# A change to a kernel

A Trainium2 kernel in raw Bass. Each change is traced through the code before it is run; then its result is given, and at the end why.

## The inputs

From the reference program:

~~~python
kernel_name = 'mk_adaln_d2_jaxref_r8_89d2e4'
~~~

The reference program's inputs, by name, type and shape:

~~~text
L0_attn_inputs: float32 [1, 2048, 128]
L0_attn_WQ: float32 [128, 128]
L0_attn_WK: float32 [128, 128]
L0_attn_WV: float32 [128, 128]
L0_ffn_Wr: float32 [128, 16]
L0_ffn_br: float32 [16]
L0_ffn_W1: float32 [16, 128, 512]
L0_ffn_b1: float32 [16, 512]
L0_ffn_W2: float32 [16, 512, 128]
L0_ffn_b2: float32 [16, 128]
L0_c: float32 [1, 128]
L0_wmod: float32 [128, 768]
L1_attn_W_qkvb: float32 [3088, 128]
L1_attn_W_o: float32 [128, 1024]
L1_attn_ln_g: float32 [128]
L1_attn_ln_b: float32 [128]
L1_ffn_gate_w: float32 [128, 16]
L1_ffn_gate_b: float32 [16]
L1_ffn_w1: float32 [16, 128, 176]
L1_ffn_b1: float32 [16, 176]
L1_ffn_w3: float32 [16, 128, 176]
L1_ffn_b3: float32 [16, 176]
L1_ffn_w2: float32 [16, 176, 128]
L1_ffn_b2: float32 [16, 128]
L1_ffn_sw1: float32 [128, 352]
L1_ffn_sb1: float32 [352]
L1_ffn_sw3: float32 [128, 352]
L1_ffn_sb3: float32 [352]
L1_ffn_sw2: float32 [352, 128]
L1_ffn_sb2: float32 [128]
L1_c: float32 [1, 128]
L1_wmod: float32 [128, 768]
~~~

## The kernel

This version passes the check below. Parts that the changes do not touch are left out, as marked.

~~~python
from contextlib import ExitStack
import concourse.bass as bass
from concourse import mybir
ALU = mybir.AluOpType
ACT = mybir.ActivationFunctionType
AX_X = mybir.AxisListType.X
F32 = mybir.dt.float32
BF16 = mybir.dt.bfloat16
I32 = mybir.dt.int32
U32 = mybir.dt.uint32
P = 128
EPS = 1e-5
def after(eng, sem, n):
    if isinstance(n, int) and n <= 0:
        return
    eng.wait_ge(sem, n)
def settle(eng, passed):
    eng.sem_inc(passed, 1)
def run_tiles(eng, n, unroll, work):
    deepest = max(lag for lag, _ in work)
    head = (-(-deepest // unroll) + 1) * unroll
    for s in range(head):
        for lag, stage in work:
            if 0 <= s - lag:
                stage(s - lag, (s - lag) % unroll, (s - lag) // unroll)
    with eng.Fori(head // unroll, n // unroll) as j:
        for u in range(unroll):
            for lag, stage in work:
                stage(unroll * j + (u - lag), (u - lag) % unroll, j + (u - lag) // unroll)
    for s in range(n, n + deepest):
        for lag, stage in work:
            if s - lag < n:
                stage(s - lag, (s - lag) % unroll, (s - lag) // unroll)
def build(nc, x, WQ, WK, WV, Wr0, br0, W1, b1, W2, b2, c01, wmod0, wmod1,
          WqkvbT, WoT, ln_g, ln_b, Wr1, br1, w1, b1e, w3, b3e, w2, b2e,
          sw1, sb1, sw3, sb3, sw2, sb2, out):
    T, D = x.shape
    NT = T // P
    E = Wr0.shape[1]
    H0 = W1.shape[2]
    C0 = H0 // P
    H1 = w1.shape[2]
    K1 = H1 // 2
# ... lines 44 to 51 left out
    TOPK = 2
    NB = 8
    SLOTS = -(-(TOPK * T // P + E - 1) // NB) * NB
# ... lines 55 to 63 left out
    with ExitStack() as ctx:
        def sb(name, shape, dt=F32):
            return ctx.enter_context(nc.sbuf_tensor(name, shape, dt))
        def sem(name):
            return ctx.enter_context(nc.semaphore(name))
# ... lines 69 to 72 left out
        W1s = big[:, 0:E * H0]
        W2s = big[:, E * H0:2 * E * H0]
        o13, o2, ob = 0, 2 * E * H1, 2 * E * H1 + 2 * E * D
        w13s = big[:, o13:o13 + 2 * E * H1]
        w2s = big[0:K1, o2:o2 + 2 * E * D]
        bias_big = sb("bias_big", [P, E * H0])
        b2B = sb("b2B", [P, E * D])
# ... lines 80 to 92 left out
        before = sb("before", [P, P], BF16)
# ... lines 94 to 104 left out
        gB = sb("gB", [P, 2, 2, D])
# ... lines 106 to 110 left out
        gates = sb("gates", [P, 2, NT, 2])
# ... lines 112 to 139 left out
        yg = [big[:, ob + 2 * D * b:ob + 2 * D * (b + 1)] for b in range(4)]
# ... lines 141 to 152 left out
        ld_w0, ld_w1, ld_l1 = sem("ld_experts0"), sem("ld_experts1"), sem("ld_layer1")
# ... lines 154 to 166 left out
                "normed": sem(name + "_normed"),
            }
        def ln_measure(dve, n, src, t, b):
            settle(dve, passed)
            dve.bn_stats(n["stats"][:, b % 2, :], src).then_inc(n["moments"], 1)
            dve.wait_ge(n["moments"], 2 * t + 1)
            settle(dve, passed)
            dve.bn_aggr(n["mv"][:, b, :], n["stats"][:, b % 2, :]).then_inc(n["moments"], 1)
        def ln_deviation(act, n, t, b):
            act.wait_ge(n["moments"], 2 * t + 2)
            act.activation(n["r"][:, b, 0:1], n["mv"][:, b, 1:2], ACT.Ln, bias=eps[:, :]).then_inc(n["rstd"], 1)
            act.wait_ge(n["rstd"], 2 * t + 1)
            act.activation(n["r"][:, b, 1:2], n["r"][:, b, 0:1], ACT.Exp, scale=-0.5).then_inc(n["rstd"], 1)
        def ln_scale(dve, n, src, t, b):
            dve.wait_ge(n["rstd"], 2 * t + 2)
            dve.tensor_scalar(n["xn"][b], src, n["mv"][:, b, 0:1], n["r"][:, b, 1:2],
                              ALU.subtract, ALU.mult).then_inc(n["normed"], 1)
        PICK, RANK, GATE = 10, 4, 4
# ... lines 185 to 206 left out
                "picked": sem(n + "picked"),
                "exps": sem(n + "exps"),
                "rank": sem(n + "rank"),
                "placed": sem(n + "placed"),
# ... lines 211 to 217 left out
        def pe_transpose(pe, r, t, b):
            pe.wait_ge(r["ln"]["normed"], t + 1)
            after(pe, r["h"], t)
            pe.transpose(r["xT_ps"], r["ln"]["xn"][b], ident[:, :]).then_inc(r["xT"], 1)
        def act_modulate(act, r, t, b):
            act.wait_ge(r["xT"], t + 1)
            after(act, r["logits"], t - 1)
            act.activation(r["hb"][:, b % 2, :], r["xT_ps"], ACT.Identity,
                           bias=r["ss"][0], scale=r["ss"][1]).then_inc(r["h"], 1)
        def pe_logits(pe, r, t, b):
            pe.wait_ge(r["h"], t + 1)
            pe.matmul(r["logits_ps"][:, b % 2, :], r["hb"][:, b % 2, :], Wr[:, r["layer"], :],
                      start=True, stop=True).then_inc(r["logits"], 1)
        def dve_pick(dve, r, t, b, q):
# ... lines 232 to 264 left out
        def act_exps(act, r, t, b, q):
            if b % 2 == 0:
                return
            h, g = b // 2, 2 * q + b // 2
            act.wait_ge(r["picked"], PICK * g + 7)
            after(act, r["gated"], GATE * (g - 1))
            act.activation(r["ex"][:, h, :], r["dx"][:, h, :], ACT.Exp).then_inc(r["exps"], 1)
        def pe_rank(pe, r, t, b, q):
            if b % 2 == 0:
                return
            h, g = b // 2, 2 * q + b // 2
            pe.wait_ge(r["picked"], PICK * (g + 1))
            after(pe, r["placed"], RANK * (g - 1) + 2)
            for i in range(2):
                o = r["rank_ps"][:, i, :]
                pe.matmul(o, before[:, :], r["pick"][:, h, i, :], start=True, stop=False)
                if i:
                    pe.matmul(o, ones[:, :], r["pick"][:, h, 0, :], start=False, stop=False)
                pe.matmul(o, ones[:, :], macc[:, r["layer"], 0, :], start=False, stop=False)
                last = pe.matmul(o, ones[:, :], macc[:, r["layer"], 1, :], start=False, stop=True)
            last.then_inc(r["rank"], 1)
        def dve_place(dve, r, t, b, q):
# ... lines 287 to 293 left out
            dve.tensor_tensor(macc[:, r["layer"], :, :], macc[:, r["layer"], :, :], r["pick"][:, h, :, :],
                              ALU.add).then_inc(r["placed"], 1)
            dve.wait_ge(r["placed"], k + 1)
            dve.tensor_tensor(r["sel"][:, h, :, :, :], r["hot"][:, h, :, :, :],
                              r["rk"][:, h, :, :].unsqueeze(2).to_broadcast([P, 2, 2, E]),
                              ALU.mult).then_inc(r["placed"], 1)
# ... lines 300 to 302 left out
            dve.wait_ge(r["placed"], k + 3)
            dve.reduce_sum(r["pf"][:, h, :], r["sel"][:, h, :, :, :].rearrange("p i k e -> p (i k) e"),
                           AX_X).then_inc(r["placed"], 1)
# ... lines 306 to 308 left out
            dve.wait_ge(r["placed"], k + 4)
            dve.tensor_scalar(r["at"][:, h, :], r["pf"][:, h, :], 1.0, None, ALU.mult).then_inc(r["gated"], 1)
            dve.wait_ge(r["gated"], GATE * g + 2)
            dve.tensor_tensor(gates[:, r["layer"], bass.ds(t - 1, 2), :],
                              r["ex"][:, h, 2 * E:2 * E + 4].rearrange("p (i k) -> p i k", i=2),
                              r["se"][:, h, 1, :].unsqueeze(2).to_broadcast([P, 2, 2]),
                              ALU.mult).then_inc(r["gated"], 1)
        def pool_double(pool, r, t, b):
            pool.wait_ge(r["ln"]["normed"], t + 1)
            settle(pool, passed)
            pool.tensor_copy(rows[:, b, 1, 0:D], rows[:, b, 0, 0:D]).then_inc(r["doubled"], 1)
            pool.tensor_copy(rows[:, b, :, D:RW].rearrange("p k a -> p (k a)").bitcast(I32),
                             result_row[:, bass.ds(t, 1), :].rearrange("p a k -> p (a k)")).then_inc(r["doubled"], 1)
        def pool_send(pool, r, t, b, q):
            if b % 2 == 0:
                return
            h, g = b // 2, 2 * q + b // 2
            pool.wait_ge(r["gated"], GATE * g + 3)
            pool.wait_ge(r["doubled"], 2 * t + 2)
            settle(pool, passed)
            for i in range(2):
                for k in range(TOPK):
                    c = 2 * i + k
                    pool.indirect_dma_start(xs[r["layer"]], bass.IndirectOffsetOnAxis(r["at"][:, h, c:c + 1], 0),
                                            rows[:, b - 1 + i, k, :], None).then_inc(r["sent"][h], 16)
        outgoing = [rows[:, b, 0, 0:D] for b in range(4)]
        ln1, ln2, ln3, ln4, ln5 = (layer_norm(f"ln{k}", outgoing if k in (2, 5) else None) for k in range(1, 6))
        small = [bank[:, 6, 2 * E * i:2 * E * (i + 1)].rearrange("p (i e) -> p i e", i=2) for i in range(2)]
        router0 = router(0, ln2, (mcol[:, 0, 2:3], mcol[:, 0, 3:4]), *small,
                         bank[:, 5, 0:P])
        router1 = router(1, ln5, (mcol[:, 1, 2:3], mcol[:, 1, 3:4]), *small,
# ... lines 340 to 343 left out
        routers = [router0, router1]
# ... lines 345 to 353 left out
        e_x = [sem(f"e_x{b}") for b in range(NB)]
        e_y = [sem(f"e_y{b}") for b in range(NB)]
        e_xT, e_xTc, e_h, e_hb, e_hT, e_hTc, e_o, e_yo = (
# ... lines 357 to 363 stand in the diff
        DS = 9
        d_eb = sem("d_exp_beta")
        d_e, d_f, d_qk, d_sum = sem("d_exp"), sem("d_feature"), sem("d_qk"), sem("d_sums")
# ... lines 367 to 369 left out
        g_x, g_st = sem("g_x"), sem("g_stored")
        g_g = [sem(f"g_results{b}") for b in range(4)]
        def zero_rows(eng, l, first, count):
            eng.wait_ge(t_ready, l + 1)
            with eng.Fori(0, count // 4) as j:
                n = [eng.value_load(tbl[0:1, bass.ds(4 * j + (first + i + 2 * P), 1)], min_val=0, max_val=T)
                     for i in range(4)]
# ... lines 377 to 382 stand in the diff
            return xres[:, bass.ds(t * D, D)]
        block = ctx.enter_context(nc.Block())
        @block.sync
        def _(sp):
            sp.dma_start(cT[:, :], c01).then_inc(ld_c, 16)
            sp.dma_start(xres[:, :].rearrange("p (t d) -> p t d", d=D),
                         x.rearrange("(t p) d -> p t d", p=P)).then_inc(ld_x, 16)
            sp.dma_start(wmod[:, 0, :], wmod0).then_inc(ld_c, 16)
            sp.dma_start(wmod[:, 1, :], wmod1).then_inc(ld_c, 16)
            for k, w in enumerate((WQ, WK, WV)):
                sp.dma_start(Wa[:, k, :], w).then_inc(ld_attn, 16)
            for k, (w, b) in enumerate(((Wr0, br0), (Wr1, br1))):
                sp.dma_start(Wr[:, k, :], w).then_inc(ld_router, 16)
                sp.dma_start(brB[:, k, :], all_row(b, E)).then_inc(ld_router, 16)
            sp.dma_start(W1s.rearrange("p (e h) -> p e h", e=E), W1.rearrange("e d h -> d e h")).then_inc(ld_w0, 16)
            sp.dma_start(W2s.rearrange("p (e c d) -> p e c d", e=E, c=C0),
                         W2.rearrange("e (c p) d -> p e c d", p=P)).then_inc(ld_w0, 16)
            sp.dma_start(bias_big[:, :], all_row(b1.rearrange("e h -> (e h)"), E * H0)).then_inc(ld_w0, 16)
            sp.dma_start(b2B[:, :], all_row(b2.rearrange("e d -> (e d)"), E * D)).then_inc(ld_w0, 16)
            sp.dma_start(Wqkvb[:, :], WqkvbT).then_inc(ld_l1, 16)
            sp.dma_start(Wo[:, :, :], WoT.rearrange("(c p) d -> p c d", p=P)).then_inc(ld_l1, 16)
            for k, w in enumerate((ln_g, ln_b)):
                sp.dma_start(lnB[:, k, :], all_row(w, D)).then_inc(ld_l1, 16)
            for k, (w, b) in enumerate(((sw1, sb1), (sw3, sb3))):
                sp.dma_start(sw13[:, k, :], w).then_inc(ld_l1, 16)
                for c, (a, m) in enumerate(SC):
                    sp.dma_start(sb13[0:m, k, c:c + 1], b[a:a + m].rearrange("(p a) -> p a", a=1)).then_inc(ld_l1, 16)
            for c, (a, m) in enumerate(SC):
                sp.dma_start(sw2s[0:m, c, :], sw2[a:a + m, :]).then_inc(ld_l1, 16)
            sp.dma_start(sb2r[:, :], sb2.rearrange("(a n) -> a n", a=1)).then_inc(ld_l1, 16)
            sp.wait_ge(s_consts, 2)
            for l in range(2):
# ... lines 415 to 421 stand in the diff
                def load(t, b, q):
                    row = sp.value_load(tbl[0:1, bass.ds(t, 1)], min_val=0, max_val=ROWS - P)
                    if l or not (isinstance(t, int) and t < NB):
                        sp.wait_ge(e_xT, l * SLOTS + t - NB + 1)
                        settle(sp, passed)
                        sp.wait_ge(e_y[b], 16 * (l * (SLOTS // NB) + q))
                        settle(sp, passed)
                    sp.dma_start(xg[b], xs[l][bass.ds(row, P), :]).then_inc(e_x[b], 16)
# ... lines 430 to 435 stand in the diff
                        settle(sp, passed)
                    sp.dma_start(yg[b], ys[l].rearrange("(n k) d -> n (k d)", k=TOPK)[bass.ds(t * P, P), :]
                                 ).then_inc((d_g, g_g)[l][b], 16)
                    if l and (not isinstance(t, int) or t >= 3):
                        put(t - 3)
                def put(t):
# ... lines 442 to 448 stand in the diff
            sp.wait_ge(g_st, 16 * NT)
        @block.gpsimd
        def _(pool):
# ... lines 452 to 460 left out
            pool.iota(result_row[:, :, :], [[TOPK * P, NT], [1, TOPK]], base=0, channel_multiplier=TOPK)
# ... lines 462 to 482 left out
            def window(t, b, q):
# ... lines 484 to 486 left out
                pool.tensor_copy(hwin[:, b, :], hT[:, bass.ds(t * P, P)]).then_inc(a_win, 1)
            run_tiles(pool, NT, 2, [(2, window)])
            pool.wait_ge(a_kv, NT - 1)
            pool.tensor_copy(hwin[:, 0, 0:2 * BAND], hT[:, T:T + 2 * BAND]).then_inc(a_win, 1)
            def scale_w2(t, b, q):
# ... lines 492 to 501 stand in the diff
                    settle(pool, passed)
                    pool.indirect_dma_start(ys[l], bass.IndirectOffsetOnAxis(xg[b][:, D:RW].bitcast(I32), 0), yo[b], None,
# ... lines 504 to 509 stand in the diff
            def residual(t, b, q):
                pool.wait_ge(ln4["normed"], t + 1)
                pool.tensor_tensor(ya[b], ln4["xn"][b], lnG[:, 0, :], ALU.mult).then_inc(d_y, 1)
                pool.wait_ge(d_y, 3 * t + 1)
# ... lines 514 to 523 stand in the diff
            run_tiles(pool, SLOTS, NB, [(4, scatter_results(1))])
        @block.scalar
        def _(act):
            act.preload_act_table_set("natural_log_exp_and_others")
            act.wait_ge(ld_c, 48)
            act.activation(sc[:, 0, :], cT[:, :], ACT.Exp, scale=-1.0).then_inc(s_silu_act, 1)
            act.wait_ge(s_consts, 3)
            act.wait_ge(s_mod_ready, 1)
            def hidden(t, b, q):
                act.wait_ge(a_xT, t + 1)
                act.activation(hT[:, bass.ds(t * P + BAND, P)], bank[:, b, 0:P], ACT.Identity,
                               bias=mcol[:, 0, 0:1], scale=mcol[:, 0, 1:2],
                               accum_out=hsum[:, bass.ds(t, 1)]).then_inc(a_h, 1)
            def keys(t, b, q):
                act.wait_ge(a_kv, t + 1)
                act.copy(kT[:, bass.ds(t * P + BAND, P)], bank[:, 2 + b, 0:P]).then_inc(a_k, 1)
# ... lines 540 to 556 left out
            run_tiles(act, NT, 4, [(0, queries), (4, lambda t, b, q: act_modulate(act, router0, t, b)), (1, exps),
                                   (2, probs), (3, lambda t, b, q: ln_deviation(act, ln2, t, b)),
                                   (4, lambda t, b, q: act_exps(act, router0, t, b, q))])
            def tokens(l, scale_shift):
                def stage(t, b, q):
                    act.wait_ge(e_xT, l * SLOTS + t + 1)
                    after(act, e_h, l * SLOTS + t - 1)
                    act.activation(xgT[b % 2], bank[:, ends[b % 2], 0:P], ACT.Identity,
                                   bias=scale_shift[0], scale=scale_shift[1]).then_inc(e_xTc, 1)
                return stage
            def relu(t, b, q):
                act.wait_ge(e_hT, t + 1)
                after(act, e_o, t - 1)
# ... lines 570 to 593 stand in the diff
                                   ACT.Relu, scale=-1.0).then_inc(d_e, 1)
# ... lines 595 to 600 stand in the diff
                act.wait_ge(d_eb, 3 * t + 2)
                after(act, d_sum, DS * (t - 1) + 7)
                act.activation(eb[:, 2:4, :], eb[:, 0:2, :], ACT.Exp, scale=-1.0).then_inc(d_eb, 1)
            def values_turned(t, b, q):
                after(act, d_o, t)
                for k in range(2):
                    act.wait_ge(d_vT, 2 * t + k + 1)
                    act.copy(vT[:, k * 512:(k + 1) * 512], bank[:, 4 + k, :]).then_inc(d_vTc, 1)
            def keep(t, b, q):
# ... lines 610 to 621 stand in the diff
                    act.wait_ge(f_h, 2 * (len(SC) * t + c) + 1)
                    after(act, f_g, len(SC) * t)
                    act.activation(shT[c][0:m, :], bank[0:m, c, :], ACT.Silu,
                                   bias=sb13[0:m, 0, c:c + 1]).then_inc(f_a, 1)
            run_tiles(act, T // 512, 1, [(0, shared_silu)])
            def silu(t, b, q):
                act.wait_ge(e_hb, SLOTS + t + 1)
                act.wait_ge(e_hT, SLOTS + t - 1)
                act.activation(act1[b % 2], hb[b % 2][:, 0:H1], ACT.Silu).then_inc(e_silu, 1)
            def act_turned(t, b, q):
                act.wait_ge(e_hT, SLOTS + t + 1)
                act.wait_ge(e_o, SLOTS + t - 1)
                act.copy(hbT[b % 2][0:K1, 0:2 * P], bank[0:K1, 3 + b % 2, 0:2 * P]).then_inc(e_hTc, 1)
            run_tiles(act, SLOTS, NB, [(2, silu), (3, act_turned), (0, tokens(1, router1["ss"]))])
        @block.vector
        def _(dve):
            steps = [0]
            def link(ins):
                steps[0] += 1
                ins.then_inc(s_silu, 1)
                dve.wait_ge(s_silu, steps[0])
# ... lines 643 to 646 left out
            dve.tensor_copy(siluB[:, :, :], sc[:, 3, :].unsqueeze(2).to_broadcast([P, 2, P])).then_inc(s_mod_used, 1)
# ... lines 648 to 660 left out
            dve.tensor_tensor(Wa[:, 2, :], Wa[:, 2, :], gB[:, 0, 0, :], ALU.mult).then_inc(s_mod_ready, 1)
            dve.wait_ge(ld_x, 16)
            dve.wait_ge(s_consts, 3)
            def values(t, b, q):
                dve.wait_ge(a_kv, t + 1)
                dve.tensor_copy(V[:, bass.ds(t * D, D)], bank[:, 4 + b, 0:D]).then_inc(a_v, 1)
            run_tiles(dve, NT, 2, [(1, lambda t, b, q: ln_scale(dve, ln1, xt(t), t, b)), (4, values),
                                   (0, lambda t, b, q: ln_measure(dve, ln1, xt(t), t, b))])
            dve.wait_ge(a_kv, NT + 1)
            dve.tensor_copy(V[0:2 * BAND, NT * D:(NT + 1) * D], bank[0:2 * BAND, 4, 0:D]).then_inc(a_v, 1)
            dve.wait_ge(a_h, NT)
            dve.reduce_sum(st6[:, 0, 0:1], hsum[:, :], AX_X).then_inc(a_hs, 1)
            dve.wait_ge(a_hs, 1)
            dve.tensor_copy(hsumB[:, :], st6[:, 0, 0:1].to_broadcast([P, P])).then_inc(a_hs, 1)
# ... lines 675 to 677 left out
            def masked(t, b, q):
# ... lines 679 to 681 left out
                dve.tensor_tensor_reduce(sm[:, b % 2, :], bank[:, 1 + b % 2, 0:WIN], band[:, :],
                                         float(D) ** -0.5, 0.0, ALU.mult, ALU.max, st6[:, 0, b:b + 1]).then_inc(b_sm, 1)
                dve.wait_ge(b_sm, t + 1)
                dve.tensor_scalar(st6[:, 1, b:b + 1], st6[:, 0, b:b + 1], -1.0, None, ALU.mult).then_inc(b_nm, 1)
            def excess(t, b, q):
# ... lines 687 to 689 left out
                dve.scalar_tensor_tensor(st6[:, 4, b:b + 1], st6[:, 3, b:b + 1], float(T - WIN), st6[:, 2, b:b + 1],
                                         ALU.mult, ALU.add).then_inc(b_pp, 1)
                dve.wait_ge(b_pp, 3 * t + 2)
                dve.reciprocal(st6[:, 5, b:b + 1], st6[:, 4, b:b + 1]).then_inc(b_pp, 1)
            def attended(t, b, q):
                dve.wait_ge(b_o, t + 1)
                dve.wait_ge(b_pp, 3 * t + 3)
                dve.scalar_tensor_tensor(ao[:, :], vtot[:, :], st6[:, 3, b:b + 1], bank[:, 4, 0:D],
                                         ALU.mult, ALU.add).then_inc(b_ao, 1)
                dve.wait_ge(b_ao, t + 1)
                dve.scalar_tensor_tensor(xt(t), ao[:, :], st6[:, 5, b:b + 1], xt(t), ALU.mult, ALU.add).then_inc(b_x, 1)
            def measure2(t, b, q):
                dve.wait_ge(b_x, t + 1)
                ln_measure(dve, ln2, xt(t), t, b)
            def norm2(t, b, q):
                wait_rows_sent(dve, router0, t, b)
                ln_scale(dve, ln2, xt(t), t, b)
            run_tiles(dve, NT, 4, [(4, norm2), (2, excess), (1, masked), (3, attended),
                                   (4, lambda t, b, q: dve_pick(dve, router0, t, b, q)), (3, measure2),
                                   (4, lambda t, b, q: dve_place(dve, router0, t, b, q))])
            link(dve.tensor_tensor(b2B[:, :].rearrange("p (e d) -> p e d", e=E), b2B[:, :].rearrange("p (e d) -> p e d", e=E),
                                   gB[:, 0, 1, :].unsqueeze(1).to_broadcast([P, E, D]), ALU.mult))
            def slot_table(l):
                r = routers[l]
                k0 = 11 * l
                def step(k, ins):
                    ins.then_inc(t_dve, 1)
                    dve.wait_ge(t_dve, k0 + k)
                dve.wait_ge(t_cnt, l + 1)
                step(1, dve.tensor_scalar(tiles_int[:, 0, :], bank[0:E, 0, 0:P], float(P - 1), None, ALU.add))
# ... lines 720 to 724 left out
                step(6, dve.tensor_tensor(cumt[:, 2, :], cumt[:, 0, :], cumt[:, 1, :], ALU.mult))
                step(7, dve.reduce_sum(sl[:, 0:1], cumt[:, 1, :], AX_X))
                step(8, dve.reduce_max(sl[:, 1:2], cumt[:, 2, :], AX_X))
                step(9, dve.tensor_scalar(sl[:, 2:3], sl[:, 1:2], slot_id[:, :], -float(P), ALU.subtract, ALU.mult))
# ... lines 729 to 737 left out
            def biased(l, width):
                def stage(t, b, q):
                    e = expert_of(dve, t)
                    dve.wait_ge(e_h, l * SLOTS + t + 1)
                    after(dve, e_hT, t - 1) if l == 0 else after(dve, e_act, t - 1)
                    dve.tensor_tensor(hb[b % 2][:, 0:width], bank[:, 1 + b % 2, 0:width],
                                      bias_big[:, bass.ds(e * width, width)], ALU.add).then_inc(e_hb, 1)
                return stage
            def result(l):
                def stage(t, b, q):
                    e = expert_of(dve, t)
                    dve.wait_ge(e_o, l * SLOTS + t + 1)
                    if l or not (isinstance(t, int) and t < NB):
                        dve.wait_ge(e_y[b], 16 * (l * (SLOTS // NB) + q))
                    dve.tensor_tensor(yo[b], bank[:, 5 + b % 2, 0:D], b2B[:, bass.ds(e * D, D)],
                                      ALU.add).then_inc(e_yo, 1)
                return stage
            dve.wait_ge(ld_w0, 64)
            run_tiles(dve, SLOTS, NB, [(1, biased(0, H0)), (3, result(0))])
            dve.wait_ge(ld_l1, 16 * (4 + 2 * (1 + len(SC)) + len(SC) + 1))
            for k in range(2):
                link(dve.tensor_tensor(lnG[:, k, :], lnB[:, k, :], gB[:, 1, 0, :], ALU.mult))
# ... lines 760 to 774 stand in the diff
                    dve.scalar_tensor_tensor(ef[:, k * HD:(k + 1) * HD],
                                             bank[:, 2 * k:2 * k + 2, :].rearrange("p a n -> p (a n)"), 0.0,
                                             ef[:, k * HD:(k + 1) * HD], ALU.max, ALU.add).then_inc(d_f, 1)
                return stage
            def feature_sums(t, b, q):
                dve.wait_ge(d_f, 2 * t + 2)
                dve.reduce_sum(qk_sums[:, :, :], ef.rearrange("p (k h d) -> p k h d", k=2, h=NH), AX_X).then_inc(d_sum, 1)
            def coefficients(t, b, q):
# ... lines 783 to 786 left out
                dve.tensor_tensor(sums[:, 1, :], qk_sums[:, 0, :], qk_sums[:, 1, :], ALU.mult).then_inc(d_sum, 1)
# ... lines 788 to 794 left out
                dve.scalar_tensor_tensor(sums[:, 4, :], sums[:, 0, :], float(DH) ** -0.5, sums[:, 3, :],
                                         ALU.mult, ALU.mult).then_inc(d_sum, 1)
                dve.wait_ge(d_sum, k0 + 6)
                dve.tensor_tensor(sums[:, 5, :], sums[:, 4, :], eb[:, 2, :], ALU.mult).then_inc(d_sum, 1)
            def weighted(t, b, q):
                k0 = DS * t
                dve.wait_ge(d_sum, k0 + 7)
                dve.wait_ge(d_v, t + 1)
                after(dve, d_vT, 2 * t)
                for k in range(2):
                    n = NH // 2
                    dve.tensor_tensor(vc[:, k * 512:(k + 1) * 512].rearrange("p (h d) -> p h d", h=n),
                                      bank[:, 4 + k, :].rearrange("p (h d) -> p h d", h=n),
                                      sums[:, 5, k * n:(k + 1) * n].unsqueeze(2).to_broadcast([P, n, DH]),
                                      ALU.mult).then_inc(d_sum, 1)
            def measure4(t, b, q):
                dve.wait_ge(d_o, t + 1)
                ln_measure(dve, ln4, attn1, t, b)
            def scale4(t, b, q):
                after(dve, d_y, 3 * (t - 2) + 1)
                ln_scale(dve, ln4, attn1, t, b)
            def measure5(t, b, q):
                dve.wait_ge(d_y, 3 * t + 3)
                ln_measure(dve, ln5, xt(t), t, b)
            def norm5(t, b, q):
# ... lines 820 to 830 stand in the diff
                    dve.wait_ge(f_h, 2 * (len(SC) * t + c) + 2)
                    dve.wait_ge(f_a, len(SC) * t + c + 1)
                    after(dve, f_o, t)
                    dve.scalar_tensor_tensor(shT[len(SC) + c][0:m, :], bank[0:m, 3 + c, :], sb13[0:m, 1, c:c + 1],
                                             shT[c][0:m, :], ALU.add, ALU.mult).then_inc(f_g, 1)
                dve.wait_ge(f_o, t + 1)
                xi = xres[:, bass.ds(t * 512, 512)]
                dve.tensor_tensor(xi, xi, bank[:, 6, :], ALU.add).then_inc(f_x, 1)
            run_tiles(dve, T // 512, 1, [(0, shared)])
# ... lines 840 to 850 stand in the diff
            pe.wait_ge(ld_c, 48)
            for l in range(2):
                for k in range(2):
# ... lines 854 to 863 left out
            def turn(t, b, q):
                pe.wait_ge(ln1["normed"], t + 1)
# ... lines 866 to 875 left out
            pe.wait_ge(a_win, NT + 1)
            pe.wait_ge(a_v, NT - 1)
# ... lines 878 to 881 left out
            pe.wait_ge(a_k, NT)
            pe.wait_ge(a_v, NT + 1)
# ... lines 884 to 910 left out
            def slot_counts(l):
                r = routers[l]
                pe.wait_ge(r["placed"], RANK * (NT // 2))
# ... lines 914 to 927 left out
            def slot_turn(l):
                def stage(t, b, q):
                    pe.wait_ge(e_x[b], 16 * (l * (SLOTS // NB) + q + 1))
                    after(pe, e_xTc, l * SLOTS + t - 1)
                    pe.transpose(bank[:, ends[b % 2], 0:P], xg[b][:, 0:D], ident[:, :]).then_inc(e_xT, 1)
                return stage
            def slot_hidden(l, w, width):
                def stage(t, b, q):
                    e = expert_of(t)
                    pe.wait_ge(e_xTc, l * SLOTS + t + 1)
                    after(pe, e_hb, l * SLOTS + t - 1)
                    pe.matmul(bank[:, 1 + b % 2, 0:width], xgT[b % 2], w[:, bass.ds(e * width, width)],
                              start=True, stop=True).then_inc(e_h, 1)
                return stage
            def slot_turn_hidden(t, b, q):
# ... lines 943 to 947 left out
            def slot_out(t, b, q):
                e = expert_of(t)
                pe.wait_ge(e_hTc, t + 1)
                after(pe, e_yo, t - 1)
                for c in range(C0):
                    last = pe.matmul(bank[:, 5 + b % 2, 0:D], hbT[b % 2][:, c * P:(c + 1) * P],
                                     W2s[:, bass.ds(e * H0 + c * D, D)], start=(c == 0), stop=(c == C0 - 1))
# ... lines 955 to 962 stand in the diff
                pe.wait_ge(ln3["normed"], t + 1)
                after(pe, d_h, t)
                after(pe, d_eb, 3 * t)
                pe.transpose(turned1, ln3["xn"][b], ident[:, :]).then_inc(d_xT, 1)
            def project(k, s):
                def stage(t, b, q):
                    pe.wait_ge(d_h, t + 1)
                    after(pe, d_f, 2 * (t - 1) + k + 1) if k < 2 else after(pe, d_vTc, 2 * t)
                    for i in range(2):
                        last = pe.matmul(bank[:, 2 * k + i, :], h3T[b], Wqkvb[:, k * HD + i * 512:k * HD + (i + 1) * 512],
                                         start=True, stop=True)
                    last.then_inc(s, 1)
                return stage
            def project_beta(t, b, q):
                pe.matmul(beta, h3T[b], Wqkvb[:, 3 * HD:3 * HD + NH], start=True, stop=True).then_inc(d_b, 1)
            def turn_values(t, b, q):
                pe.wait_ge(d_sum, DS * (t + 1))
                for k in range(2):
                    for c in range(4):
                        last = pe.transpose(bank[:, 4 + k, c * P:(c + 1) * P], vc[:, (4 * k + c) * P:(4 * k + c + 1) * P],
                                            ident[:, :])
# ... lines 984 to 1001 stand in the diff
                for c, (a, m) in enumerate(SC):
                    after(pe, f_g, len(SC) * t)
                    for k in range(2):
                        pe.matmul(bank[0:m, 3 * k + c, :], sw13[:, k, a:a + m], hT[:, bass.ds(t * 512, 512)],
                                  start=True, stop=True).then_inc(f_h, 1)
            def shared_out(t, b, q):
                pe.wait_ge(f_g, len(SC) * (t + 1))
                after(pe, f_x, t)
                for i in range(4):
                    o = bank[:, 6, i * D:(i + 1) * D]
                    pe.matmul(o, onerow[:, :], sb2r[:, :], start=True, stop=False)
                    for c, (a, m) in enumerate(SC):
# ... lines 1014 to 1018 left out
            def slot_turn_act(t, b, q):
                pe.wait_ge(e_act, t + 1)
                after(pe, e_hTc, SLOTS + t - 1)
                for c in range(2):
                    last = pe.transpose(bank[0:K1, 3 + b % 2, c * P:(c + 1) * P], act1[b % 2][:, c * K1:(c + 1) * K1],
                                        ident[:, :])
                last.then_inc(e_hT, 1)
            def slot_out1(t, b, q):
                e = expert_of(t)
                pe.wait_ge(e_hTc, SLOTS + t + 1)
                after(pe, e_yo, SLOTS + t - 1)
                for c in range(2):
# ... lines 1031 to 1040 stand in the diff
    from concourse.bass_utils import run_bass_kernel_spmd
    a = {k: np.ascontiguousarray(v) for k, v in inputs.items()}
    T, D = a["L0_attn_inputs"].shape[1:]
    NH, DH = 16, 64
# ... lines 1045 to 1070 left out
~~~

## The check

Each version is built for the chip and then run in the instruction-level simulator with its race detector on. The run must end, and the outputs must be finite and agree with the reference within bounds. A version can fail by a data race, a semaphore race, a deadlock, NaN or inf, wrong values, a read of memory that it has not written, or a refusal by the build. The simulator fills memory that was never written with NaN and refuses most reads of bytes that still belong to an earlier tile.

## Change 1, to the kernel above

~~~diff
--- before.py
+++ after.py
@@ -357,7 +357,7 @@
             sem("e_xT"), sem("e_xTc"), sem("e_hidden"), sem("e_hb"), sem("e_hT"), sem("e_hTc"),
             sem("e_out"), sem("e_yo"))
         e_silu, e_act = sem("e_silu"), sem("e_act")
-        d_x = sem("d_x")
+        d_x, d_gy = sem("d_x"), sem("d_gated_results")
         d_g = [sem(f"d_results{b}") for b in range(4)]
         w2_scaled, w2_steps = sem("w2_scaled"), sem("w2_steps")
         d_xT, d_h, d_q, d_k, d_v, d_b = sem("d_xT"), sem("d_h"), sem("d_q"), sem("d_k"), sem("d_v"), sem("d_beta")
@@ -377,6 +377,16 @@
                 for i in range(4):
                     eng.dma_start(xs[l][bass.ds(4 * REGION * j + n[i] + (first + i) * REGION, P), :],
                                   zeros[:, :]).then_inc(z_sent, 16)
+        def combine(eng, layer, gathered, signal, k):
+            def stage(t, b, q):
+                if k == 0:
+                    eng.wait_ge(gathered[b], 16 * (q + 1))
+                else:
+                    eng.wait_ge(signal, 2 * t + 1)
+                g = gates[:, layer, bass.ds(t, 1), :].rearrange("p a k -> p (a k)")
+                eng.scalar_tensor_tensor(xt(t), yg[b][:, k * D:(k + 1) * D], g[:, k:k + 1], xt(t),
+                                         ALU.mult, ALU.add).then_inc(signal, 1)
+            return stage
         def all_row(ap, n):
             return ap.rearrange("(a n) -> a n", a=1).to_broadcast([P, n])
         def xt(t):
@@ -415,7 +425,7 @@
                 sp.dma_start(xs[l][DUMMY:ROWS, :].rearrange("(k p) d -> p k d", p=P),
                              zeros[:, :].unsqueeze(1).to_broadcast([P, SPARE, RW])).then_inc(z_sent, 16)
             for l in range(2):
-                zero_rows(sp, l, 0, E // 2)
+                zero_rows(sp, l, 0, (E // 2, E)[l])
                 sp.wait_ge(z_sent, 32 + 16 * E * (l + 1))
                 for h in range(2):
                     sp.wait_ge(routers[l]["sent"][h], 16 * NT)
@@ -430,6 +440,18 @@
                 run_tiles(sp, SLOTS, NB, [(0, load)])
                 for b in range(NB):
                     sp.wait_ge(e_y[b], 16 * (l + 1) * (SLOTS // NB))
+                def weights1(t, b, q):
+                    e = bass.ds(t, 1)
+                    w13v = w13s.rearrange("p (e k h) -> p e k h", e=E, k=2)
+                    bv = bias_big[:, 0:2 * E * H1].rearrange("p (e k h) -> p e k h", e=E, k=2)
+                    for k, (w, bias) in enumerate(((w1, b1e), (w3, b3e))):
+                        sp.dma_start(w13v[:, e, k, :], w[e, :, :].rearrange("e d h -> d e h")).then_inc(ld_w1, 16)
+                        sp.dma_start(bv[:, e, k, :], bias[e, :].rearrange("(a e) h -> a e h", a=1)
+                                     .to_broadcast([P, 1, H1])).then_inc(ld_w1, 16)
+                    sp.dma_start(w2s.rearrange("p (e c d) -> p e c d", e=E, c=2)[:, e, :, :],
+                                 w2[e, :, :].rearrange("e (c p) d -> p e c d", p=K1)).then_inc(ld_w1, 16)
+                    sp.dma_start(b2B[:, :].rearrange("p (e d) -> p e d", e=E)[:, e, :],
+                                 b2e[e, :].rearrange("(a e) d -> a e d", a=1).to_broadcast([P, 1, D])).then_inc(ld_w1, 16)
                 def results(t, b, q):
                     if not (isinstance(t, int) and t < 4):
                         sp.wait_ge((d_x, g_x)[l], 2 * (t - 3))
@@ -442,7 +464,12 @@
                     sp.wait_ge(g_x, 2 * t + 2)
                     settle(sp, passed)
                     sp.dma_start(out[bass.ds(t * P, P), :], xt(t)).then_inc(g_st, 16)
-                run_tiles(sp, NT, 4, [(0, results)])
+                if l == 0:
+                    sp.wait_ge(e_o, SLOTS)
+                    sp.wait_ge(e_yo, SLOTS)
+                    run_tiles(sp, NT, 4, [(0, results), (2, weights1)])
+                else:
+                    run_tiles(sp, NT, 4, [(0, results)])
                 if l:
                     for t in range(NT - 3, NT):
                         put(t)
@@ -492,10 +519,10 @@
                 w = W2s[:, bass.ds(t * H0, H0)].rearrange("p (c d) -> p c d", c=C0)
                 pool.tensor_tensor(w, w, gB[:, 0, 1, :].unsqueeze(1).to_broadcast([P, C0, D]),
                                    ALU.mult).then_inc(w2_scaled, 1)
-            assert E == NT
+            run_tiles(pool, NT, 4, [(4, lambda t, b, q: pool_double(pool, router0, t, b)),
+                                    (4, lambda t, b, q: pool_send(pool, router0, t, b, q))])
             pool.wait_ge(ld_w0, 64)
-            run_tiles(pool, NT, 4, [(4, lambda t, b, q: pool_double(pool, router0, t, b)), (0, scale_w2),
-                                    (4, lambda t, b, q: pool_send(pool, router0, t, b, q))])
+            run_tiles(pool, E, 4, [(0, scale_w2)])
             def scatter_results(l):
                 def stage(t, b, q):
                     pool.wait_ge(e_yo, l * SLOTS + t + 1)
@@ -504,6 +531,11 @@
                                             bounds_check=TOPK * T - 1, oob_is_err=False).then_inc(e_y[b], 16)
                 return stage
             run_tiles(pool, SLOTS, NB, [(4, scatter_results(0))])
+            def add_results(t, b, q):
+                for k in range(TOPK):
+                    pool.wait_ge(d_gy, 2 * t + k + 1)
+                    after(pool, d_x, 2 * t + k)
+                    pool.tensor_tensor(xt(t), xt(t), yg[b][:, k * D:(k + 1) * D], ALU.add).then_inc(d_x, 1)
             def product(t, b, q):
                 pool.wait_ge(d_f, 2 * t + 2)
                 pool.tensor_tensor(rf[:, 0:HD], ef[:, 0:HD], ef[:, HD:2 * HD], ALU.mult).then_inc(d_qk, 1)
@@ -514,10 +546,10 @@
                 pool.tensor_tensor(ya[b], ya[b], lnG[:, 1, :], ALU.add).then_inc(d_y, 1)
                 pool.wait_ge(d_y, 3 * t + 2)
                 pool.tensor_tensor(xt(t), xt(t), ya[b], ALU.add).then_inc(d_y, 1)
-            run_tiles(pool, NT, 4, [(4, residual), (2, product),
-                                    (5, lambda t, b, q: pool_double(pool, router1, t, b)),
-                                    (5, lambda t, b, q: pool_send(pool, router1, t, b, q))])
-            pool.wait_ge(ld_w1, 96)
+            run_tiles(pool, NT, 4, [(7, lambda t, b, q: pool_send(pool, router1, t, b, q)),
+                                    (5, lambda t, b, q: pool_double(pool, router1, t, b)), (2, product), (3, residual),
+                                    (0, add_results)])
+            pool.wait_ge(ld_w1, 96 * E)
             w = w2s.rearrange("p (e d) -> p e d", d=D)
             pool.tensor_tensor(w, w, gB[0:K1, 1, 1, :].unsqueeze(1).to_broadcast([K1, 2 * E, D]),
                                ALU.mult).then_inc(w2_scaled, 1)
@@ -570,24 +602,19 @@
                 act.activation(hbT[b % 2], bank[:, 3 + b % 2, :], ACT.Relu).then_inc(e_hTc, 1)
             zero_rows(act, 0, E // 2, E // 2)
             run_tiles(act, SLOTS, NB, [(2, relu), (0, tokens(0, router0["ss"]))])
-            act.wait_ge(e_o, SLOTS)
-            act.wait_ge(e_yo, SLOTS)
-            w13v = w13s.rearrange("p (e k h) -> p e k h", e=E, k=2)
-            bv = bias_big[:, 0:2 * E * H1].rearrange("p (e k h) -> p e k h", e=E, k=2)
-            for k, (w, b) in enumerate(((w1, b1e), (w3, b3e))):
-                act.dma_start(w13v[:, :, k, :], w.rearrange("e d h -> d e h")).then_inc(ld_w1, 16)
-                act.dma_start(bv[:, :, k, :], b.rearrange("(a e) h -> a e h", a=1)
-                              .to_broadcast([P, E, H1])).then_inc(ld_w1, 16)
-            act.dma_start(w2s.rearrange("p (e c d) -> p e c d", e=E, c=2),
-                          w2.rearrange("e (c p) d -> p e c d", p=K1)).then_inc(ld_w1, 16)
-            act.dma_start(b2B[:, :], all_row(b2e.rearrange("e d -> (e d)"), E * D)).then_inc(ld_w1, 16)
+            def gate_results(t, b, q):
+                act.wait_ge(d_g[b], 16 * (q + 1))
+                for k in range(TOPK):
+                    y = yg[b][:, k * D:(k + 1) * D]
+                    g = gates[:, 0, bass.ds(t, 1), :].rearrange("p a k -> p (a k)")[:, k:k + 1]
+                    act.activation(y, y, ACT.Copy, scale=g).then_inc(d_gy, 1)
             def hidden1(t, b, q):
                 act.wait_ge(d_xT, t + 1)
                 after(act, d_o, t - 3)
                 act.activation(h3T[b], turned1, ACT.Identity,
                                bias=mcol[:, 1, 0:1], scale=mcol[:, 1, 1:2]).then_inc(d_h, 1)
-            def feature_parts(t, b, q):
-                for k, (ready, bk) in enumerate(((d_q, 0), (d_k, 2))):
+            def feature_parts(k, ready, bk):
+                def stage(t, b, q):
                     act.wait_ge(ready, t + 1)
                     after(act, d_sum, DS * (t - 1) + 2)
                     act.activation(rf[:, k * HD:(k + 1) * HD], bank[:, bk:bk + 2, :].rearrange("p a n -> p (a n)"),
@@ -595,6 +622,8 @@
                     act.wait_ge(d_e, 4 * t + 2 * k + 1)
                     act.activation(ef[:, k * HD:(k + 1) * HD], rf[:, k * HD:(k + 1) * HD], ACT.Exp,
                                    scale=-1.0).then_inc(d_e, 1)
+                return stage
+            def beta_parts(t, b, q):
                 act.wait_ge(d_b, t + 1)
                 act.activation(eb[:, 0, :], beta, ACT.Relu, scale=-1.0).then_inc(d_eb, 1)
                 act.activation(eb[:, 1, :], beta, ACT.Abs).then_inc(d_eb, 1)
@@ -610,12 +639,11 @@
                 act.wait_ge(router1["h"], t + 1)
                 act.copy(hT[:, bass.ds(t * P, P)], router1["hb"][:, b % 2, :]).then_inc(f_in, 1)
             run_tiles(act, NT, 4, [
-                (3, values_turned), (1, lambda t, b, q: ln_deviation(act, ln3, t, b)),
-                (4, lambda t, b, q: ln_deviation(act, ln5, t, b)), (2, feature_parts),
-                (5, lambda t, b, q: act_modulate(act, router1, t, b)), (5, keep), (1, hidden1),
-                (5, lambda t, b, q: act_exps(act, router1, t, b, q)),
-                (3, lambda t, b, q: ln_deviation(act, ln4, t, b))])
-            zero_rows(act, 1, E // 2, E // 2)
+                (2, feature_parts(0, d_q, 0)), (4, lambda t, b, q: ln_deviation(act, ln5, t, b)),
+                (1, lambda t, b, q: ln_deviation(act, ln3, t, b)), (3, values_turned),
+                (2, feature_parts(1, d_k, 2)), (2, beta_parts), (3, lambda t, b, q: ln_deviation(act, ln4, t, b)),
+                (6, lambda t, b, q: act_exps(act, router1, t, b, q)), (1, hidden1),
+                (5, lambda t, b, q: act_modulate(act, router1, t, b)), (5, keep), (0, gate_results)])
             act.preload_act_table_set("silu_and_others")
             def shared_silu(t, b, q):
                 for c, (a, m) in enumerate(SC):
@@ -760,15 +788,9 @@
             for c, (a, m) in enumerate(SC):
                 link(dve.tensor_tensor(sw2s[0:m, c, :], sw2s[0:m, c, :], gB[0:m, 1, 1, :], ALU.mult))
             link(dve.tensor_tensor(sb2r[:, :], sb2r[:, :], gB[0:1, 1, 1, :], ALU.mult))
-            def combine(layer, gathered, signal):
-                def stage(t, b, q):
-                    dve.wait_ge(gathered[b], 16 * (q + 1))
-                    g = gates[:, layer, bass.ds(t, 1), :].rearrange("p a k -> p (a k)")
-                    for k in range(TOPK):
-                        dve.scalar_tensor_tensor(xt(t), yg[b][:, k * D:(k + 1) * D], g[:, k:k + 1], xt(t),
-                                                 ALU.mult, ALU.add).then_inc(signal, 1)
-                        dve.wait_ge(signal, 2 * t + k + 1)
-                return stage
+            def measure3(t, b, q):
+                dve.wait_ge(d_x, 2 * t + 2)
+                ln_measure(dve, ln3, xt(t), t, b)
             def feature(k):
                 def stage(t, b, q):
                     dve.wait_ge(d_e, 4 * t + 2 * k + 2)
@@ -820,11 +842,10 @@
                 wait_rows_sent(dve, router1, t, b)
                 ln_scale(dve, ln5, xt(t), t, b)
             run_tiles(dve, NT, 4, [
-                (5, norm5), (1, combine(0, d_g, d_x)), (1, lambda t, b, q: ln_measure(dve, ln3, xt(t), t, b)),
-                (4, measure5), (2, feature(0)), (1, lambda t, b, q: ln_scale(dve, ln3, xt(t), t, b)),
-                (2, feature(1)), (2, feature_sums),
-                (5, lambda t, b, q: dve_pick(dve, router1, t, b, q)), (2, coefficients),
-                (5, lambda t, b, q: dve_place(dve, router1, t, b, q)), (2, weighted), (3, measure4), (3, scale4)])
+                (4, measure5), (1, measure3), (7, lambda t, b, q: dve_place(dve, router1, t, b, q)),
+                (6, lambda t, b, q: dve_pick(dve, router1, t, b, q)), (5, norm5), (2, feature(0)),
+                (1, lambda t, b, q: ln_scale(dve, ln3, xt(t), t, b)), (2, feature(1)), (2, feature_sums),
+                (3, measure4), (2, coefficients), (3, scale4), (2, weighted)])
             slot_table(1)
             def shared(t, b, q):
                 for c, (a, m) in enumerate(SC):
@@ -840,11 +861,11 @@
             def gated(t, b, q):
                 dve.wait_ge(e_silu, t + 1)
                 dve.tensor_tensor(act1[b % 2], act1[b % 2], hb[b % 2][:, H1:2 * H1], ALU.mult).then_inc(e_act, 1)
-            dve.wait_ge(ld_w1, 96)
+            dve.wait_ge(ld_w1, 96 * E)
             link(dve.tensor_tensor(b2B[:, :].rearrange("p (e d) -> p e d", e=E), b2B[:, :].rearrange("p (e d) -> p e d", e=E),
                                    gB[:, 1, 1, :].unsqueeze(1).to_broadcast([P, E, D]), ALU.mult))
             run_tiles(dve, SLOTS, NB, [(1, biased(1, 2 * H1)), (2, gated), (4, result(1))])
-            run_tiles(dve, NT, 4, [(0, combine(1, g_g, g_x))])
+            run_tiles(dve, NT, 4, [(0, combine(dve, 1, g_g, g_x, 0)), (0, combine(dve, 1, g_g, g_x, 1))])
         @block.tensor
         def _(pe):
             pe.wait_ge(s_mod_used, 1)
@@ -955,8 +976,8 @@
                 last.then_inc(e_o, 1)
             pe.wait_ge(ld_w0, 64)
             pe.wait_ge(w2_scaled, E)
-            run_tiles(pe, SLOTS, NB, [(1, slot_hidden(0, W1s, H0)), (2, slot_turn_hidden), (3, slot_out),
-                                      (0, slot_turn(0))])
+            run_tiles(pe, SLOTS, NB, [(1, slot_hidden(0, W1s, H0)), (0, slot_turn(0)), (2, slot_turn_hidden),
+                                      (3, slot_out)])
             pe.wait_ge(e_yo, SLOTS)
             pe.wait_ge(ld_l1, 16 * (4 + 2 * (1 + len(SC)) + len(SC) + 1))
             def turn1(t, b, q):
@@ -984,18 +1005,23 @@
                     last.then_inc(d_vT, 1)
             def attn_out(t, b, q):
                 pe.wait_ge(d_vTc, 2 * t + 2)
-                if b % 2 == 1 and not (isinstance(t, int) and t < 3):
-                    pe.wait_ge(router1["placed"], RANK * (2 * q + (b - 3) // 2) + 1)
+                if b % 2 == 0:
+                    if not (isinstance(t, int) and t < 4):
+                        pe.wait_ge(router1["picked"], PICK * (2 * q + b // 2 - 2) + 1)
+                elif not (isinstance(t, int) and t < 5):
+                    pe.wait_ge(router1["placed"], RANK * (2 * q + (b - 5) // 2) + 1)
                 pe.matmul(attn1, h3T[b], ident[:, :], start=True, stop=False)
                 for c in range(HD // P):
                     last = pe.matmul(attn1, vT[:, c * P:(c + 1) * P], Wo[:, c, :],
                                      start=False, stop=(c == HD // P - 1))
                 last.then_inc(d_o, 1)
-            run_tiles(pe, NT, 4, [(3, turn_values), (2, project(0, d_q)),
-                                  (5, lambda t, b, q: pe_transpose(pe, router1, t, b)), (2, project(1, d_k)),
-                                  (2, project_beta), (5, lambda t, b, q: pe_logits(pe, router1, t, b)), (1, turn1),
-                                  (2, project(2, d_v)), (5, lambda t, b, q: pe_rank(pe, router1, t, b, q)),
-                                  (3, attn_out)])
+            def router_turn1(t, b, q):
+                pe.wait_ge(ln4["normed"], min(t + 3, NT) if isinstance(t, int) else t + 3)
+                pe_transpose(pe, router1, t, b)
+            run_tiles(pe, NT, 4, [(2, project(0, d_q)), (3, turn_values), (2, project(1, d_k)), (3, attn_out),
+                                  (2, project(2, d_v)), (2, project_beta), (1, turn1), (5, router_turn1),
+                                  (5, lambda t, b, q: pe_logits(pe, router1, t, b)),
+                                  (6, lambda t, b, q: pe_rank(pe, router1, t, b, q))])
             slot_counts(1)
             pe.wait_ge(f_in, NT)
             def shared_hidden(t, b, q):
@@ -1031,10 +1057,10 @@
                     last = pe.matmul(bank[:, 5 + b % 2, 0:D], hbT[b % 2][0:K1, c * P:(c + 1) * P],
                                      w2s[:, bass.ds(e * 2 * D + c * D, D)], start=(c == 0), stop=(c == 1))
                 last.then_inc(e_o, 1)
-            pe.wait_ge(ld_w1, 96)
+            pe.wait_ge(ld_w1, 96 * E)
             pe.wait_ge(w2_scaled, E + 1)
-            run_tiles(pe, SLOTS, NB, [(1, slot_hidden(1, w13s, 2 * H1)), (3, slot_turn_act), (4, slot_out1),
-                                      (0, slot_turn(1))])
+            run_tiles(pe, SLOTS, NB, [(1, slot_hidden(1, w13s, 2 * H1)), (0, slot_turn(1)), (3, slot_turn_act),
+                                      (4, slot_out1)])
 def kernel(**inputs):
     import numpy as np
     import concourse.bacc as bacc
~~~

### Trace

1. Hunks in order.
 - New semaphore `d_gy`.
 - `combine` moves to outer scope and is split by `k`.
 - SP zeroes all `E` regions of layer 1.
 - SP gets `weights1`, per-expert loads into `w13s`, `bias_big`, `w2s`, `b2B` on `ld_w1`, after `e_o` and `e_yo`.
 - Pool sends layer 0 rows before `scale_w2`; the assert on E goes.
 - Pool gets `add_results` (`d_x`) and new lags.
 - Act loses the weight loads and `zero_rows(act, 1, ...)`, gains `gate_results` (in place on `yg`, `d_gy`), and splits `feature_parts`.
 - DVE gets `measure3` and new lags; the final `combine` becomes two stages.
 - PE reorders its slot loops and layer 1 stages, and changes the `attn_out` waits; `router_turn1` is new.
 - `ld_w1` waits become `96 * E`.

2. Counts. `weights1` issues 2·2 + 2 = 6 DMAs, so 96 per expert and `96 * E` in all. It runs NT times; the passing code asserted `E == NT`, so every expert loads once. Shapes: `w[e, :, :]` is [1,D,H1] turned to [D,1,H1], matching `w13v[:, e, k, :]`; the bias becomes [P,1,H1]; w2 becomes [K1,1,2,D]. `z_sent`: 32 for the dummies, then E DMAs per layer, 16·E·(l+1), whether split E/2+E/2 or all on SP. These agree.

3. Do the weight loads overwrite live data? `W1s` and `W2s` are read by PE before `e_o` reaches SLOTS, and `bias_big` and `b2B` by DVE before `e_yo` does. SP waits on both before `run_tiles`. Layer 1 raises `e_o` further only after `ld_w1`, so no wrong increment can satisfy the wait. `yg` starts at `ob`, past `w2s`. Closed.

4. Layer 0 results, tile 0: SP fills `yg[0]`, Act waits `d_g[0]` 16 and scales the halves (`d_gy` 1, 2), and Pool waits `d_gy` 1, adds (`d_x` 1), waits `d_gy` 2 and `d_x` 1, adds (`d_x` 2). Tile 4: SP waits `d_x` 2·(4-3) = 2, which is tile 0 finished, before reloading `yg[0]`. Last tile: `d_x` 2·NT. `measure3` waits `2 * t + 2`. Pool works in SBUF only. The Act scale is a [P,1] fp32 operand, which the Trainium skill allows for ACTIVATE; Copy is in every table set.

5. Who orders `gates` before Act reads it? DVE writes it in `dve_place`, then later raises `e_yo` from the same queue. Pool scatters after `e_yo`, SP gathers after `e_y`, and Act waits on the gather. The skill calls the VectorE queue strict FIFO; the semaphore chain sits behind many later DVE operations. No gap appears.

6. Run-tiles head: the deepest lag was 5 and is now at most 7 on DVE and Pool; (ceil(7/4)+1)·4 = 12, the same head as (ceil(5/4)+1)·4. Thus no new out-of-range tile. `min(t + 3, NT)` caps the tail; in the loop, t + 3 = s - 2 stays below NT.

7. Can the engines lock? Take step s = 3.
 - Act's `feature_parts(0)` for tile 1 needs PE `project(0)`, first at that step.
 - `ln_deviation` of ln3 tile 2 needs DVE `measure3(2)`, fed by Pool `add_results(2)` at step 2, itself fed by the end of Act step 2.
 - `values_turned(0)` needs `turn_values(0)`, second on PE, fed by `weighted(0)` at DVE step 2.
 - `attn_out(0)` follows; DVE `measure4(0)` waits for it, then `coefficients(1)` needs Pool `product(1)`, placed before `residual(0)`.
 - `scale4(0)` needs Act's ln4 deviation, which needs `beta_parts(1)`, already fed by PE `project_beta(1)`.
 Every edge points to an earlier step or an earlier place. No cycle.

8. Later step, general s. DVE `place(s-7)` needs rank from PE step s-1; `pick(s-6)` needs logits from s-1. `norm5(t)` at step t+5 waits for rows t-4: even t pairs with odd tile t-3, sent at Pool step t+4, whose `place` is at DVE step t+4. Already issued. `router_turn1(t)` waits ln4 `normed` t+3, tile t+2, scaled at DVE step t+5; its `attn_out` is earlier in that PE step. It closes.

9. Does PE overwrite `attn1` before DVE reads it? `attn_out(t)` follows `turn_values(t)`, which waits `d_sum` DS·(t+1). For t = 1 that is `weighted(1)`, at DVE step 3, listed after `scale4(0)`. Thus the previous tile is read first.

10. Bank 6 holds logits and rank; the bank of `attn1` and of router 1's `xT_ps` is in left-out lines, so sharing is taken as the worst case.
 - `attn_out(4)`, step 7, waits `picked` 1: pair 0's first pick instruction, logits having been issued at steps 5 and 6.
 - `attn_out(5)`, step 8, waits `placed` RANK·0+1: index 2 + (1-5)//2 = 0, rank issued at step 7 after `attn_out(4)`.
 - `attn_out(7)`: 2 + (3-5)//2 = 1, pair 1, rank at step 9, before step 10.
 - `attn_out(3)`, step 6, skips: no rank exists yet and pair 0's second logits come after it.
 Whether the first pick instruction is the only logits read lies in left-out lines.

11. Does a logits or transpose write then meet DVE reading `attn1`? The ln4 wait in `router_turn1` has tile s-3 scaled first. Tail, s = NT+3, has no `attn_out`: `router_turn1(NT-2)` waits ln5 `normed` NT-1, and DVE lists `pick` before `norm5`, so pick(NT-3) has read. At NT+4, `normed` NT comes after `place(NT-3)`. At NT+5, rank waits `picked`. Closed by DVE order.

12. Other banks. `turn1(t)` waits `d_eb` 3t, all of beta t-1; `project_beta(t)` follows `project(0)`, which waited `d_h` t+1. `project(2)` waits `d_vTc` 2t, so banks 4 and 5 are copied. The slot loops: `slot_turn(s)` waits `e_xTc` for tile s-2, the same `ends` bank; its load needs only a scatter of tile s-8. Moving it forward makes no cycle.

13. Removed waits: Act loses `e_o` and `e_yo`, but its first layer 1 instruction waits `d_g`, which SP issues after both. Act loses `t_ready` 2 before `shared_silu`; that stage waits `f_h`, which follows `slot_counts(1)` on PE. What `shT` shares memory with is not shown.

14. Final `combine`: the `k` = 1 stage waits `signal` 2t+1 and `put` waits 2t+2. Tiles use separate `xt`, and four tiles in a row use separate `yg`. `xt` is defined before the call runs.

15. Weighing: no printed line shows a fault. The riskiest access is the PE write into bank 6 after `attn_out`, closed by `pe.wait_ge(ln4["normed"], ...)` and the new `picked` and `placed` waits. What remains is the left-out pick and alias lines. The forecast is a pass.

Verdict before the run: it passes the check (chance of passing: 77 in 100).

### Result

The version failed with a data race.

~~~text
RaceCondition: Single-core race (core 0)
READ(b2B) without proper synchronization with prior op WRITE(b2B) that updates ld_experts0 to 64, but this READ only waited on ld_experts0 >= 0. The prior op is SDMA packets on HWDGE queue of SP (qSPDynamicHW) engines 0,1,2,3,4,5,6,7,8,9,10,11,12,13,14,15 (#13 on engine 0).
Prior Instruction I-66 :  SP DMACopy out=[dt.float32@b2B_set:[[2048, 128], [1, 2048]]] in=[dt.float32@in_b2_set:[[0, 128], [1, 2048]]] queue=qSPDynamicHW mode=Copy oob_is_err=True cce_op=AluOpType.bypass single_packet=False ant_dge_precooked=True  update:S[ld_experts0]+=16
Current Instruction I-5135 : DVE TensorTensor out=[dt.float32@b2B_set:[[2048, 128], [1, 2048]]] in=[dt.float32@b2B_set:[[2048, 128], [1, 2048]], dt.float32@gB_set+128:[[512, 128], [0, 16], [1, 128]]] op=AluOpType.mult  update:S[silu_steps]++1
~~~

## Trying a fix

DVE's `link(dve.tensor_tensor(b2B...` after the layer 0 tile loop, I-5135, reads `b2B`. SP's fourth load on `ld_w0` (`ld_experts0`), I-66, writes it and brings the count to 64. DVE has no wait on that count there: its `dve.wait_ge(ld_w0, 64)` stands below `slot_table`, before the expert loop. Formerly Pool waited for 64 before the loop with `pool_send`, and DVE's `wait_rows_sent` in `norm2` likely passed that order on; its body is left out. The change moved the Pool wait behind that loop, just before `scale_w2`, so the order is gone. A repair must order the read after the `b2B` load, and on `ld_w0`, which four loads share, that takes the full count, 64. A wait on DVE directly before the read does so without delaying Pool's sends again. The other printed users of these four loads follow a wait for 64 on Pool, PE or DVE.

~~~diff
--- before.py
+++ after.py
@@ -736,4 +736,5 @@
                                    (4, lambda t, b, q: dve_pick(dve, router0, t, b, q)), (3, measure2),
                                    (4, lambda t, b, q: dve_place(dve, router0, t, b, q))])
+            dve.wait_ge(ld_w0, 64)
             link(dve.tensor_tensor(b2B[:, :].rearrange("p (e d) -> p e d", e=E), b2B[:, :].rearrange("p (e d) -> p e d", e=E),
                                    gB[:, 0, 1, :].unsqueeze(1).to_broadcast([P, E, D]), ALU.mult))
~~~

DVE now waits for the full count of four DMAs, 64, before `b2B` is read and rewritten. SP issues those loads before its first wait, so the new wait cannot close a cycle, and no counter changes. The later identical wait becomes harmless. The remaining risk is a second fault in the reordered layer 1 loops, where bank sharing and the pick body rest on left-out lines; the trace's walk through them found none. Chance of passing: 83 in 100.

The patched version passed the check.

The run confirms that one DVE wait for 64, put before the `b2B` multiply, is enough for the check; the patched version was not run on a chip. It cures the fault. The wait also stands ahead of layer 0's slot table, whose printed lines use none of these loads; the multiply could instead stand below the later `dve.wait_ge(ld_w0, 64)`. That the order once came through `wait_rows_sent` remains a guess at a left-out body, marked "likely" in the try.

## Why change 1 failed

The deciding rule, from the Trainium skill's DMA page, is that only the full semaphore count says that the data has landed. Before the change Pool's wait for it came ahead of the row sends, and DVE's multiply was likely covered only through them. On a chip, nothing else orders the two: a late load would be multiplied stale, or would overwrite the product with the unscaled bias. How often the load is late there was not measured.

The trace in hindsight. Step 1 records the change as "Pool sends layer 0 rows before `scale_w2`", and no later step takes up the moved `pool.wait_ge(ld_w0, 64)`. Step 13, "Removed waits", counts only Act's. No step asks which engine relied on Pool's wait through the sent rows.

Step 3 tested `b2B` only at the end of its layer 0 life, against the `weights1` reload. It did not ask what orders the first load before its first use.

The printed code showed the gap: the `b2B` multiply stands before `dve.wait_ge(ld_w0, 64)`, and nothing printed on DVE ahead of it waits on `ld_w0`. Step 15's "no printed line shows a fault" is therefore false. The patched version needed no other edit, and the counts recounted in steps 2, 6, 9 and 10 hold.

To carry over. When a wait on a DMA load moves behind a loop that signals other engines, look for every use of the loaded buffers on those engines that has no wait of its own, since the loop's signals may have carried the order.
